# A change to a kernel

A Trainium2 kernel in raw Bass. Each change is traced through the code before it is run; then its result is given, and at the end why.

## The inputs

The reference program's inputs, by name, type and shape:

~~~text
x: float32 [2048, 256]
adj: float32 [2048, 2048]
L0_gnn_weight: float32 [256, 256]
L0_gnn_bias: float32 [256]
L0_gnn_node_w: float32 [256, 1]
L0_gnn_edge_w: float32 [256, 256]
L1_gnn_W_sa: float32 [256, 256]
L1_gnn_a_sa: float32 [1, 512]
L1_gnn_W_gcnb: float32 [256, 256]
L1_gnn_b_gcnb: float32 [256]
L1_gnn_Wa: float32 [1, 512]
L1_gnn_ba: float32 [1]
L1_gnn_Wb: float32 [1, 512]
L1_gnn_bb: float32 [1]
L2_gnn_weight: float32 [256, 256]
L3_gnn_W1: float32 [256, 512]
L3_gnn_b1: float32 [512]
L3_gnn_W2: float32 [512, 512]
L3_gnn_b2: float32 [512]
L3_gnn_W3: float32 [512, 256]
L3_gnn_b3: float32 [256]
~~~

## The kernel

This version passes the check below. Parts that the changes do not touch are left out, as marked.

~~~python
from contextlib import ExitStack
import numpy as np
import concourse.bass as bass
from concourse import mybir
F32 = mybir.dt.float32
F32R = mybir.dt.float32r
BF16 = mybir.dt.bfloat16
F16 = mybir.dt.float16
ALU = mybir.AluOpType
ACT = mybir.ActivationFunctionType
AX_X = mybir.AxisListType.X
RMAX = bass.bass_isa.ReduceOp.max
RADD = bass.bass_isa.ReduceOp.add
HI, LO = 0, 1
class Chain:
    def __init__(self, eng, sem):
        self.eng, self.sem, self.base, self.n = eng, sem, 0, 0
    def link(self, ins):
        ins.then_inc(self.sem, 1)
# ... lines 20 to 29 left out
        eng.wait_ge(sem, value)
def pause(eng, turns):
    eng.sem_inc(turns, 1)
def tile(tensor, t):
    return tensor[:, bass.ds(t, 1), :].rearrange("p a d -> p (a d)")
def build(nc, x_in, adj_in, w0_in, b0_in, node_in, edge_in, wsa_in, asa_in, wg_in, bg_in,
          wa_in, ba_in, wb_in, bb_in, wl2_in, W1_in, b1_in, W2_in, b2_in, W3_in, b3_in, out):
    N, D = x_in.shape
    HID = W1_in.shape[1]
    P = 128
    T = N // P
    KD = D // P
    KH = HID // P
    CB = 512
    B = N // CB
    TB = CB // P
    HALF = N // 2
    BIG = 2.0 ** 53
    FAR = 1.0e38
    EPS = 1e-5
    SLOPE = 0.01
    XS = 2048.0
    TOP = 16384.0
    RE = 6
    DEEP = RE // 2
# ... lines 55 to 61 stand in the diff
    ROW_BANK = (2, 3, 0, 1)
    P0 = [(what, b, f) for what, b in (("turn", 0), ("turn", 1), ("h", 0), ("turn", 2), ("h", 1), ("turn", 3), ("h", 2),
                                       ("h", 3)) for f in range(KD)]
    P0_SUP = len(P0)
    P0_GROUPS = P0_SUP + T
    TURNS, GROUP, KEPT = T // 2, 4 * KD * P, 3
    LATER_LOADED = {9: 4}
    PLACES = 75
    SUMMED = {t: t - 2 if t < TB - 1 else t - 3 for t in range(2, T) if t != TB - 1}
    HIGH_ROUND = {T - 4: range(0, 2), T - 3: range(2, 6), T - 2: range(6, 10)}
    LOW_ROUND = {T - 2: range(0, 4), T - 1: range(4, 9)}
    TURN_BANK = (4, 5, 6, 6, 6, 7, 6, 6)
    AGG_EARLY = 8
    AGG_FIRST = (2, 2, 1, 1, 1, 1)
    assert HID == CB and N == 2 * 8 * P
    def kept_banks(t):
        return range(max(TB, t + 1) // TB, B) if t < T - 1 else ()
    def banks_kept(t, last):
        return sum(len(kept_banks(r)) for r in range(t)) + sum(c <= last for c in kept_banks(t))
    def kept_places():
        until, first_at = [0] * PLACES, {}
        for r in range(T - 1):
            for c in kept_banks(r):
                tiles = range(max(TB * c, r + 1), TB * c + TB)
                at = next(s for s in range(PLACES) if len(until[s:s + len(tiles)]) == len(tiles)
                          and all(last <= r for last in until[s:s + len(tiles)]))
                until[at:at + len(tiles)] = tiles
# ... lines 89 to 99 left out
    with ctx:
# ... lines 101 to 106 left out
        before = ExitStack()
# ... lines 108 to 111 left out
        before = ExitStack()
# ... lines 113 to 118 left out
        before = ExitStack()
# ... lines 120 to 156 left out
        def rows_at(k, last):
            return sum(ROW_AT[t] == k for t in range(TB, last + 1))
        wlf = in_room(0, KD, D)
        W2f = in_room(0, KH, HID)
        W3f = in_room(0, KH, D)
        ob = in_room(KH * D, 2, D)
# ... lines 163 to 195 left out
        agg = pair(lay123, "agg", [P, KD, CB])
        lay1 = ExitStack()
        H = pair(lay1, "H", [P, T, D + 2])
# ... lines 199 to 210 left out
        lay1.close()
        lay23 = ExitStack()
        hf = sb(lay23, "hf", [P, 2, CB])
        hh = pair(lay23, "hh", [P, KH, CB])
        b1c = sb(lay23, "b1c", [P, KH])
        b2c = sb(lay23, "b2c", [P, KH])
        w12 = ExitStack()
        W1s = pair(w12, "W1s", [P, KD, HID])
        W2s = pair(w12, "W2s", [P, KH, HID])
        W1f = sb(w12, "W1f", [P, KD, HID])
        w12.close()
        w3 = ExitStack()
        W3s = pair(w3, "W3s", [P, KH, D])
        F = sb(w3, "F", [P, T, D])
        w3.close()
        sb(lay23, "gap", [P, (3 * KD + 2 * KH) * HID])
        wl2 = ExitStack()
        wls = pair(wl2, "wls", [P, KD, D])
        wl2.close()
        G = sb(lay23, "G", [P, T + AHEAD, HID])
        lay23.close()
        lay123.close()
        ps = ctx.enter_context(nc.psum_tensor("ps", [P, 8, CB], F32))
        def bank(n, cols=CB):
# ... lines 235 to 240 stand in the diff
            q = (t % 2 * 2 + part) * KD + k
            return xT16[:, t // 2 % KEPT, q * P:(q + 1) * P]
        def adj(b, jt):
            return adjT[:, bass.ds(b, 1), jt, :].rearrange("p a c -> p (a c)")
        def g16(t, part, c0=0, cols=HID):
            slot = t if t < STORED else t + AHEAD
            return G[:, slot, :].bitcast(F16)[:, part * HID + c0:part * HID + c0 + cols]
        f16 = x16[:, :, :, :].rearrange("p a t d -> p (a t d)").rearrange("p (t c) -> p t c", t=T)
        x_first, x_landed = sem("x_first"), [sem(f"x_landed{c}") for c in range(B)]
        we_landed, we_ready = sem("we_landed"), sem("we_ready")
        w0_landed, adj_landed = sem("w0_landed"), [sem(f"adj_landed{k}") for k in range(AB)]
        bias1_landed = sem("bias1_landed")
        wt1_landed, wt2_landed = sem("wt1_landed"), sem("wt2_landed")
        wh_landed, w3_landed = sem("wh_landed"), sem("w3_landed")
        const_ready = sem("const_ready")
        w_ready = sem("w_ready")
        wp_hi, wp_ready = sem("wp_hi"), sem("wp_ready")
        p0_mm, p0_hi, p0_lo = sem("p0_mm"), sem("p0_hi"), sem("p0_lo")
        node_max, node_gmax, node_neg = sem("node_max"), sem("node_gmax"), sem("node_neg")
        node_exp, node_sum = sem("node_exp"), sem("node_sum")
        s_kept, row0_placed = sem("s_kept"), sem("row0_placed")
        e_mm, e_read, e_maxed = sem("e_mm"), sem("e_read"), sem("e_maxed")
        adjT_landed = [sem(f"adjT_landed{k}") for k in range(AB)]
        row_landed, row_turned = ([sem(f"{name}{k}") for k in range(2)] for name in ("row_landed", "row_turned"))
# ... lines 265 to 275 left out
        agg_mm, agg_hi, agg_lo = sem("agg_mm"), sem("agg_hi"), sem("agg_lo")
# ... lines 277 to 286 left out
        o2_mm, relu_ready, y2_ready = sem("o2_mm"), sem("relu_ready"), sem("y2_ready")
        h_mm, h_f, h_lo = sem("h_mm"), sem("h_f"), sem("h_lo")
        r_mm, r_copied, r_maxed = sem("r_mm"), sem("r_copied"), sem("r_maxed")
# ... lines 290 to 293 left out
        CREDITS = {"act": ((h_f, 2), (r_copied, 2), (relu_ready, TB)), "dve": ((h_lo, 2), (r_maxed, 2), (y2_ready, 2))}
# ... lines 295 to 297 left out
        def _(sp):
            x_tiles = x_in.rearrange("(t p) d -> p t d", p=P)
            sp.dma_start(x[:, 0:2, :], x_tiles[:, 0:2, :]).then_inc(x_first, 16)
            for c in range(B):
                tiles = slice(TB * c if c else 2, TB * c + TB)
                sp.dma_start(x[:, tiles, :], x_tiles[:, tiles, :]).then_inc(x_landed[c], 16)
# ... lines 304 to 361 left out
        def _(pool):
# ... lines 363 to 411 left out
            def conv_high(t):
                pool.wait_ge(y_normed, t + 1)
                nc.gpsimd.tensor_scalar(x16[:, HI, t, :], x[:, t, :], XS, None, ALU.mult).then_inc(conv_hi, 1)
# ... lines 415 to 463 left out
            own.link(nc.gpsimd.tensor_copy(W3s[HI][:, :, :], W3f[:, :, :]))
            nc.gpsimd.tensor_tensor(W3s[LO][:, :, :], W3f[:, :, :], W3s[HI][:, :, :].bitcast(F32), ALU.subtract) \
# ... lines 466 to 482 left out
        def _(pe):
            mm = nc.tensor.matmul
            def project(to, s, cols, w, width, tiles=None):
                tiles = tiles or range(KD)
                for k in tiles:
                    for a, b in ((HI, HI), (HI, LO), (LO, HI)):
                        ins = mm(to, s[a][:, k, cols], w[b][:, k, 0:width],
                                 start=(k == 0 and (a, b) == (HI, HI)),
                                 stop=(k == tiles[-1] and a == LO))
                return ins
            pe.wait_ge(const_ready, 3)
            def group0(n):
                if n >= 4:
                    pe.wait_ge(p0_lo, n - 3)
                to = 4 + n % 4
                if n < P0_SUP:
                    what, b, f = P0[n]
                    if what == "turn":
                        for k in range(TB):
                            if k % 2 == 0:
                                pe.wait_ge(x_landed[b] if b or k else x_first, 16)
                            ins = nc.tensor.transpose(ps[:, to, k * P:(k + 1) * P],
                                                      x[:, b * TB + k, f * P:(f + 1) * P], ident[:, :])
                    else:
                        pe.wait_ge(we_ready, 1)
                        pe.wait_ge(p0_lo, P0.index(("turn", b, KD - 1)) + 1)
                        for k in range(KD):
                            for p, q in ((HI, HI), (HI, LO), (LO, HI)):
                                ins = mm(bank(to), wes[p][:, k, f * P:(f + 1) * P], xT0[q][:, k, b * CB:(b + 1) * CB],
                                         start=(k == 0 and (p, q) == (HI, HI)), stop=(k == KD - 1 and p == LO))
                else:
                    t = n - P0_SUP
                    pe.wait_ge(w_ready, 1)
                    ins = project(bank(to, D + 2), xT0, slice(t * P, (t + 1) * P), w0s, D + 2)
                ins.then_inc(p0_mm, 1)
            def scores(t):
# ... lines 519 to 522 left out
                for c in range(B):
# ... lines 524 to 527 left out
                    for m in range(TB * c, min(own, TB * c + TB)):
                        ins = nc.tensor.transpose(ps[:, c, (m - TB * c) * P:(m - TB * c + 1) * P],
                                                  kept[:, kept_at(m, t), :], ident[:, :])
                    first, last = max(own, TB * c), TB * c + TB
                    for k in range(KD) if first < last else ():
                        for p, q in ((HI, HI), (HI, LO), (LO, HI)):
                            ins = mm(ps[:, c, (first - TB * c) * P:CB],
                                     hT[p][:, k, t * P:(t + 1) * P], hT[q][:, k, first * P:last * P],
                                     start=(k == 0 and (p, q) == (HI, HI)), stop=(k == KD - 1 and p == LO))
                    ins.then_inc(e_mm, 1)
            def weighted(t):
# ... lines 539 to 542 left out
                for jt in range(T):
                    if t == 0 and jt % TB == 0:
                        pe.wait_ge(sup_lo, jt // TB + 1)
                    for part, c0 in ((HI, 0), (HI, D), (LO, 0)):
                        ins = mm(bank(6 + u, D), PT(part, t)[:, jt, :], sup[:, jt, c0:c0 + D],
                                 start=(jt == 0 and (part, c0) == (HI, 0)), stop=(jt == T - 1 and part == LO))
                ins.then_inc(pv_mm, 1)
# ... lines 550 to 556 left out
            for t in range(2, T):
                scores(t)
                if t == 6:
                    pe.wait_ge(wsmax_ready, 1)
                    nc.tensor.transpose(bank(4, P), gw[:, 0:1].to_broadcast([P, P]), ident[:, :]).then_inc(wsmax_all, 1)
                if t in SUMMED:
                    weighted(SUMMED[t])
            def turn16(g):
                to = TURN_BANK[g]
# ... lines 566 to 572 left out
                if to in TURN_BANK[:g]:
                    pe.wait_ge(t16_read, max(n for n in range(g) if TURN_BANK[n] == to) + 1)
                for i in range(2):
                    for part in (HI, LO):
                        for k in range(KD):
                            q = (2 * i + part) * KD + k
                            ins = nc.tensor.transpose(bank16(to)[:, q * P:(q + 1) * P],
                                                      x16[:, part, 2 * g + i, k * P:(k + 1) * P], identb[:, :])
                ins.then_inc(t16_mm, 1)
            def project16(g):
# ... lines 583 to 590 left out
                for t in (2 * g, 2 * g + 1):
                    for k in range(KD):
                        for p, q in ((HI, HI), (HI, LO), (LO, HI)):
                            ins = mm(bank(t % 4, D + 4), turned16(t, p, k), w16[:, q, k, :],
                                     start=(k == 0 and (p, q) == (HI, HI)), stop=(k == KD - 1 and p == LO))
                ins.then_inc(p1_mm, 1)
            def left_row(b):
# ... lines 598 to 604 left out
                for k in range(TB):
                    ins = nc.tensor.transpose(ps[:, 6 if b == 2 else 7, k * P:(k + 1) * P],
                                              ex[:, b * TB + k, 1:2].to_broadcast([P, P]), ident[:, :])
                ins.then_inc(sl_mm, 1)
            def aggregate_tiles(layer, b, f, jts):
                for jt in jts:
                    if jt == 0:
                        n = layer * B + b
# ... lines 613 to 616 left out
                    if f == 0 and isinstance(b, int) and b == 0:
                        pe.wait_ge(conv_lo, layer * T + jt + 1)
                    for part in (HI, LO):
                        ins = mm(bank(agg_bank(layer, b, f)), x16[:, part, jt, f * P:(f + 1) * P],
                                 adj(b, jt), start=(jt == 0 and part == HI),
                                 stop=(jt == T - 1 and part == LO))
                    if jt == T - 1:
                        ins.then_inc(agg_mm, 1)
            def aggregate(layer, b, f):
                aggregate_tiles(layer, b, f, range(T))
# ... lines 627 to 649 left out
            def attend(b, pair):
                pe.wait_ge(es_lo, b * PAIRS + pair + 1)
                for jt in (2 * pair, 2 * pair + 1):
                    for k in range(TB):
                        if jt == 0 and b:
                            pe.wait_ge(z_ready, (b - 1) * TB + k + 1)
                        for p, q in ((HI, HI), (HI, LO), (LO, HI)):
                            ins = mm(bank(k, D + 2), es[p][:, (b * T + jt) % RE, k * P:(k + 1) * P], H[q][:, jt, :],
                                     start=(jt == 0 and (p, q) == (HI, HI)), stop=(jt == T - 1 and p == LO))
                ins.then_inc(e_used, 1)
            def neighbours(b):
                pe.wait_ge(agg_lo, (b + 1) * KD)
                for k in range(TB):
                    project(bank(G_BANK[k], D + 2), agg, slice(k * P, (k + 1) * P), wgs, D + 2).then_inc(g_mm, 1)
            def block1(b):
                first, tiles = (0, AGG_TILES) if b else (AGG_EARLY, AGG_FIRST)
                wait_from(pe, g_ev, b * TB)
                if b:
                    for k in range(2):
                        pe.wait_ge(row_turned[k], 16 * rows_at(k, b * TB + TB - 1))
                for pair in range(PAIRS):
                    if pair < len(tiles):
                        for jt in range(first, first + tiles[pair]):
                            for f in range(KD):
                                aggregate_tiles(0, b, f, (jt,))
                        first += tiles[pair]
                    if b == 0 and pair == 0:
                        left_row(2)
                        left_row(3)
                        pe.wait_ge(H_ready, 2)
                        pe.wait_ge(p1_lo, T)
                    attend(b, pair)
                    if pair == len(tiles) - 1:
                        if b == 0:
                            pe.wait_ge(sl_read, B)
                        neighbours(b)
# ... lines 686 to 698 stand in the diff
                    aggregate_tiles(1, 0, f, (jt,))
# ... lines 700 to 707 stand in the diff
                pe.wait_ge(agg_lo, (2 * B + b + 1) * KD)
                for o in range(KH):
                    pe.wait_ge(h_f, 2 + b * KH + o - 1)
                    for k in range(KD):
                        for p, q in ((HI, HI), (HI, LO), (LO, HI)):
                            ins = mm(bank(o % 2), W1s[p][:, k, o * P:(o + 1) * P], agg[q][:, k, :],
                                     start=(k == 0 and (p, q) == (HI, HI)), stop=(k == KD - 1 and p == LO))
                    ins.then_inc(h_mm, 1)
            def rows(b, ws, width, last=False, uncounted=0, tiles=range(TB)):
                for k in tiles:
                    n = b * TB + k
                    if last and k >= 2:
                        pe.wait_ge(h_f, 2 + (b + 1) * KH)
                    else:
                        pe.wait_ge(r_copied, 2 + n - 1 - uncounted)
                    to = ROW_BANK[k] if last else 2 + k % 2
                    for o in range(KH):
                        if k == 0:
                            pe.wait_ge(h_lo, 2 + b * KH + o + 1)
                        for p, q in ((HI, HI), (HI, LO), (LO, HI)):
                            ins = mm(bank(to, width), hh[p][:, o, k * P:(k + 1) * P], ws[q][:, o, :],
                                     start=(o == 0 and (p, q) == (HI, HI)), stop=(o == KH - 1 and p == LO))
                    ins.then_inc(r_mm, 1)
            pe.wait_ge(diag_gone, TB)
            for jt in range(T):
# ... lines 733 to 735 left out
            for b in range(1, B):
# ... lines 737 to 739 left out
                rows(b - 1, W2s, HID, tiles=range(TB - (b == B - 1)))
                aggregate(2, b, 1)
            rows(B - 2, W2s, HID, tiles=(TB - 1,))
            hidden1(B - 1)
            rows(B - 1, W2s, HID, last=True)
            pe.drain().then_inc(h1_done, 1)
            def hidden2(b, o):
                pe.wait_ge(h_f, 2 + (B + b - 1) * KH + o + 1)
                for jt in range(T):
                    for part in (HI, LO):
                        ins = mm(bank(4 + o), g16(jt, part, o * P, P), adj(b, jt),
                                 start=(jt == 0 and part == HI), stop=(jt == T - 1 and part == LO))
                ins.then_inc(h_mm, 1)
            for i, jt in enumerate(ORDER):
                pe.wait_ge(c3_lo, i + 1)
                for o in range(KH):
                    for part in (HI, LO):
                        ins = mm(bank(4 + o), g16(jt, part, o * P, P), adj(0, jt),
                                 start=(i == 0 and part == HI), stop=(i == T - 1 and part == LO))
                    if i == T - 1:
                        ins.then_inc(h_mm, 1)
            pe.wait_ge(wp_ready, 3)
            with pe.Fori(1, B) as b:
                hidden2(b, 0)
# ... lines 764 to 770 stand in the diff
                for k in range(TB):
                    for part in (HI, LO):
                        ins = mm(bank(4 + k, D), adjT[:, 0, jt, k * P:(k + 1) * P], f16[:, jt, part * D:part * D + D],
                                 start=(i == 0 and part == HI), stop=(i == T - 1 and part == LO))
                    if i == T - 1:
                        ins.then_inc(o3_mm, 1)
            def out3(b, k):
                if not isinstance(b, int):
                    pe.wait_ge(o3_read, TB * b + k - TB + 1)
                for jt in range(T):
                    for part in (HI, LO):
                        ins = mm(bank(k, D), adjT[:, bass.ds(b, 1), jt, k * P:(k + 1) * P].rearrange("p a c -> p (a c)"),
                                 f16[:, jt, part * D:part * D + D], start=(jt == 0 and part == HI),
                                 stop=(jt == T - 1 and part == LO))
                ins.then_inc(o3_mm, 1)
            for k in range(TB):
                out3(1, k)
            with pe.Fori(2, B) as b:
                for k in range(TB):
                    out3(b, k)
        @block.scalar
        def _(act):
            own = Chain(act, act_own)
            for s, n in CREDITS["act"]:
                act.sem_inc(s, n)
            run = nc.scalar.activation
            def group0(n):
                act.wait_ge(p0_mm, n + 1)
                if n < P0_SUP:
                    what, b, f = P0[n]
                    to = (xT0 if what == "turn" else hT)[HI][:, f, b * CB:(b + 1) * CB]
                    run(to, bank(4 + n % 4), ACT.Copy).then_inc(p0_hi, 1)
                else:
                    run(supf[:, n - P0_SUP, :], bank(4 + n % 4, D), ACT.Copy).then_inc(p0_hi, 1)
            def make_fill(t):
# ... lines 806 to 808 left out
                run(fill[:, t % 2, :], adjb[:, t % AB, :], ACT.Copy, scale=BIG, bias=-BIG,
                    accum_out=deg[:, t:t + 1]).then_inc(fill_ready, 1)
            def keep_row(t):
                for c in kept_banks(t):
# ... lines 813 to 815 left out
                    to = kept[:, at:at + TB * c + TB - first, :].rearrange("p a b -> p (a b)")
                    run(to if t else em[:, 1, c * CB:c * CB + CB], ps[:, c, (first - TB * c) * P:CB], ACT.Copy) \
                        .then_inc(s_kept, 1)
            def place_row0():
                act.wait_ge(s_kept, banks_kept(1, -1))
                act.wait_ge(p0_mm, P0_GROUPS)
                run(kept[:, 0:T - TB, :].rearrange("p a b -> p (a b)"), em[:, 1, CB:N], ACT.Copy).then_inc(row0_placed, 1)
            def exp_row(t):
                act.wait_ge(e_maxed, t + 1)
                run(em[:, t % 2, :], em[:, t % 2, :], ACT.Exp, bias=negm[:, t:t + 1], accum_out=Z[:, t:t + 1]) \
                    .then_inc(exp_done, 1)
            def p_high(t):
                wait_from(act, PT_landed[HI], 16 * t)
                act.wait_ge(exp_done, t + 1)
                for h in range(2):
                    cols = slice(h * HALF, (h + 1) * HALF)
                    if t:
                        act.wait_ge(p_lo, 2 * t - 1 + h)
                    run(ph[:, cols], em[:, t % 2, cols], ACT.Copy, scale=TOP).then_inc(p_hi, 1)
# ... lines 835 to 850 left out
            run(nl[:, :], nl[:, :], ACT.Exp, bias=nst[:, 2:3], accum_out=nst[:, 3:4]).then_inc(node_exp, 1)
            act.wait_ge(scale_ready, 1)
            for c in range(TB):
                part0 = slice(c * T // TB, (c + 1) * T // TB)
                run(sup[:, part0, 0:D], supf[:, part0, :], ACT.Copy, scale=g1[:, 2:3]).then_inc(sup_hi, 1)
            def conv_high(tiles):
                for t in tiles:
# ... lines 858 to 860 left out
                    run(x16[:, HI, t, :], x[:, t, :], ACT.Copy, scale=XS).then_inc(conv_hi, 1)
# ... lines 862 to 868 left out
                if t + 1 < T:
                    make_fill(t + 1)
                if t + 1 == TB - 1:
                    keep_row(t + 1)
                exp_row(t)
                p_high(t)
                conv_high(HIGH_ROUND.get(t, ()))
            conv_high(range(10, 13))
            def turned_read(g):
                act.wait_ge(t16_mm, g + 1)
                act.wait_ge(e_read, 2 * T)
                if g >= KEPT:
                    act.wait_ge(p1_mm, g - KEPT + 1)
                run(xT16[:, g % KEPT, :], bank16(TURN_BANK[g]), ACT.Copy).then_inc(t16_read, 1)
            def projected(g):
                act.wait_ge(p1_mm, g + 1)
                two, at = slice(2 * g, 2 * g + 2), 2 * (g % 2)
                own.link(run(vj[:, two, :], ps[:, at:at + 2, D:D + 1], ACT.Exp, scale=gw[:, 4:5]))
                for i in range(2):
                    t = 2 * g + i
                    run(H[HI][:, t, 0:D], bank(at + i, D), ACT.Copy, scale=vj[:, t, :]).then_inc(p1_hi, 1)
            def column(first, last):
                run(H[HI][:, first:last, D:D + 1], vj[:, first:last, :], ACT.Copy).then_inc(H_ready, 1)
            def left_row(b):
                act.wait_ge(sl_mm, b + 1)
# ... lines 894 to 900 stand in the diff
                wait_from(act, e_used, n + 1 - DEEP)
                own.link(run(es[HI][:, s, :], tm[:, s, :], ACT.Exp, scale=SLOPE - 1.0))
                run(tm[:, s, :], tm[:, s, :], ACT.Exp, scale=SLOPE - 1.0).then_inc(ef_ready, 1)
            def gates(b):
                act.wait_ge(g_ev, (b + 1) * TB)
                run(gate[:, :, :], gate[:, :, :], ACT.Tanh, scale=0.5).then_inc(gate_tanh, 1)
            def gated(b):
                act.wait_ge(gate_ready, b + 1)
                for k in range(TB):
                    run(g4[:, k, :], g4[:, k, :], ACT.Copy, scale=gate[:, k, 1:2]).then_inc(gated_ready, 1)
            def sigmoid(b, k):
                m = b * TB + k
                act.wait_ge(z_ready, m + 1)
                own.link(run(z[:, k, :], z[:, k, :], ACT.Tanh, scale=0.5))
                act.wait_ge(y_normed, T + m - 1)
                run(y[:, k % 2, :], z[:, k, :], ACT.Copy, scale=0.5, bias=0.5).then_inc(sig_ready, 1)
            def conv_high(layer, t, scale):
                act.wait_ge(y_normed, layer * T + t + 1)
                run(x16[:, HI, t, :], x[:, t, :], ACT.Copy, scale=scale).then_inc(conv_hi, 1)
            def block1(b):
                for pair in range(DEEP, PAIRS):
                    if b and pair - DEEP < TB:
                        sigmoid(b - 1, pair - DEEP)
                    edge_exp(b, pair)
                    if pair == 6:
# ... lines 926 to 949 left out
            left_row(1)
            edge_exp(0, 1)
            left_row(2)
            left_row(3)
            act.wait_ge(ex_ready, 1)
            run(wi[:, :], ex[:, :, 1], ACT.Exp, scale=SLOPE).then_inc(w_exp, 1)
            edge_exp(0, 2)
            for b in range(B):
                block1(b)
            for t in range(2 * TB, T - TB):
                conv_high(1, t, dsc[:, t:t + 1])
            sigmoid(B - 1, 0)
            sigmoid(B - 1, 1)
            sigmoid(B - 1, 2)
            conv_high(1, T - 4, dsc[:, T - 4:T - 3])
            sigmoid(B - 1, 3)
            for t in range(T - 3, T):
                conv_high(1, t, dsc[:, t:t + 1])
            act.drain().then_inc(l1_done, 1)
            def relu2(b, tiles=range(TB)):
                for k in tiles:
                    n = b * TB + k
                    act.wait_ge(o2_mm, n + 1)
                    act.wait_ge(y2_ready, 2 + n - 1)
                    run(xb[:, k % 2, :], bank(k, D), ACT.Relu, scale=dinv[:, bass.ds(n, 1)]).then_inc(relu_ready, 1)
# ... lines 975 to 983 stand in the diff
                for t in range(3 * k, 3 * k + 3):
                    conv_high(2, t, XS)
            for t in range(T - TB, T):
                conv_high(2, t, XS)
            act.wait_ge(wh_landed, 80)
            for f, s in ((W1f[:, :, :], W1s), (W2f, W2s)):
                run(s[HI][:, :, :], f, ACT.Copy).then_inc(wp_hi, 1)
            act.drain().then_inc(l2_done, 1)
            act.wait_ge(l2_done, 4)
            act.wait_ge(wh_landed, 80)
            def hidden(b, o, frm, bias, scale):
                n = b * KH + o
                act.wait_ge(h_mm, n + 1)
                run(hh[HI][:, o, :], bank(frm), ACT.Relu, bias=bias[:, o:o + 1], scale=scale)
                act.wait_ge(r_maxed, 2 + n - 1)
                run(hf[:, o % 2, :], bank(frm), ACT.Relu, bias=bias[:, o:o + 1], scale=scale).then_inc(h_f, 1)
            def rows(b, to, first, width, tiles=range(TB)):
                for k in tiles:
                    act.wait_ge(r_mm, b * TB + k + 1)
                    run(tile(to, b * TB + k + first), bank(2 + k % 2, width), ACT.Copy).then_inc(r_copied, 1)
            def mid(b):
                for o in range(KH):
                    hidden(b, o, o % 2, b1c, 1.0)
                rows(b, G, AHEAD, HID, range(TB - (b == B - 2)))
            agg_high(2, 0, 0)
# ... lines 1009 to 1013 left out
            rows(B - 2, G, AHEAD, HID, (TB - 1,))
            for o in range(KH):
                hidden(B - 1, o, o % 2, b1c, 1.0)
            act.wait_ge(scale_ready, 2)
            for jt in ORDER:
                if jt >= STORED:
                    act.wait_ge(r_mm, jt + 1)
                    frm = bank(ROW_BANK[jt - STORED], HID)
# ... lines 1022 to 1025 left out
                run(g16(jt, HI), frm, ACT.Copy, scale=g1[:, 2:3]).then_inc(c3_hi, 1)
            act.drain().then_inc(h1_done, 1)
            act.wait_ge(h1_done, 4)
            for o in range(KH):
                hidden(B, o, 4 + o, b2c, g1[:, 3:4])
            with act.Fori(1, B) as b:
                rows(B + b - 1, F, -B * TB, D)
                for o in range(KH):
                    hidden(B + b, o, 4 + o, b2c, g1[:, 3:4])
            act.wait_ge(scale_ready, 3)
            for jt in ORDER:
                if jt >= STORED:
                    act.wait_ge(r_mm, T + jt + 1)
                    frm = bank(ROW_BANK[jt - STORED], D)
                else:
                    frm = F[:, jt, :]
                run(f16[:, jt, 0:D], frm, ACT.Copy, scale=g1[:, 2:3]).then_inc(c3_hi, 1)
            act.drain().then_inc(h2_done, 1)
        @block.vector
        def _(dve):
# ... lines 1046 to 1048 left out
            tt, stt, ts = nc.vector.tensor_tensor, nc.vector.scalar_tensor_tensor, nc.vector.tensor_scalar
# ... lines 1050 to 1052 left out
            def low(to, frm, high):
                return tt(to, frm, high.bitcast(F32), ALU.subtract)
            def normed(m, u, to):
                dve.wait_ge(rstd_ready, m + 1)
                ts(to, y[:, u, :], mv[:, u, 0:1], rstd[:, u, 1:2], ALU.subtract, ALU.mult).then_inc(y_normed, 1)
# ... lines 1058 to 1066 left out
            for n, (what, b, f) in enumerate(P0):
# ... lines 1068 to 1073 left out
                parts, cols = (xT0 if what == "turn" else hT), slice(b * CB, (b + 1) * CB)
                low(parts[LO][:, f, cols], bank(4 + n % 4), parts[HI][:, f, cols]).then_inc(p0_lo, 1)
# ... lines 1076 to 1079 left out
            def masked_max(t, u, h):
# ... lines 1081 to 1084 left out
                cols = slice(h * HALF, (h + 1) * HALF)
                nc.vector.tensor_tensor_reduce(out=em[:, u, cols], in0=banks, in1=fill[:, t % 2, cols], scale=1.0,
                                               scalar=-3.0e38, op0=ALU.add, op1=ALU.max,
                                               accum_out=mx[:, u, h:h + 1]).then_inc(e_read, 1)
            def p_low(t, u):
                wait_from(dve, PT_landed[LO], 16 * t)
                for h in range(2):
                    dve.wait_ge(p_hi, 2 * t + h + 1)
                    cols = slice(h * HALF, (h + 1) * HALF)
                    stt(pl[:, cols], em[:, u, cols], TOP, ph[:, cols], ALU.mult, ALU.subtract).then_inc(p_lo, 1)
            def final0(t, u):
# ... lines 1096 to 1101 left out
                stt(y[:, u, :], bank(6 + u, D), rowf[:, u, 2:3], xb[:, u, :], ALU.mult, ALU.add).then_inc(pv_read, 1)
# ... lines 1103 to 1112 left out
            def weight_products():
                dve.wait_ge(wt1_landed, 7 * 16)
                for k in range(KD):
                    for g, c in ((0, D), (1, 0)):
                        own.link(nc.vector.tensor_tensor_reduce(
                            out=scr, in0=wsx[:, k, 0:D], in1=arow[:, c:c + D], scale=1.0, scalar=0.0,
# ... lines 1119 to 1121 left out
            def weight_parts():
                dve.wait_ge(wsmax_all, 1)
                own.link(nc.vector.reduce_max(gw[:, 1:2], bank(4, P), AX_X))
                own.link(ts(gw[:, 3:4], gw[:, 1:2], 1e-30, 1.0 / TOP, ALU.max, ALU.mult))
                own.link(nc.vector.reciprocal(gw[:, 2:3], gw[:, 3:4]))
                own.link(ts(gw[:, 3:4], gw[:, 3:4], 1.0 / XS, None, ALU.mult))
                own.link(ts(gw[:, 4:5], gw[:, 3:4], -SLOPE, None, ALU.mult))
                own.link(ts(w16[:, HI, :, :], wsx, gw[:, 2:3], None, ALU.mult))
                stt(w16[:, LO, :, :], wsx, gw[:, 2:3], w16[:, HI, :, :], ALU.mult, ALU.subtract) \
                    .then_inc(w16_ready, 1)
            def conv_first(tiles):
                for t in tiles:
# ... lines 1134 to 1136 left out
                    stt(x16[:, LO, t, :], x[:, t, :], XS, x16[:, HI, t, :], ALU.mult, ALU.subtract) \
                        .then_inc(conv_lo, 1)
            def projected(g):
                two, at = slice(2 * g, 2 * g + 2), 2 * (g % 2)
                dve.wait_ge(p1_hi, 2 * g + 2)
                ts(ex[:, two, :], ps[:, at:at + 2, D:D + 4], gw[:, 3:4], None, ALU.mult).then_inc(ex_made, 1)
                for i in range(2):
                    t = 2 * g + i
                    stt(H[LO][:, t, 0:D], bank(at + i, D), vj[:, t, :], H[HI][:, t, 0:D].bitcast(F32),
# ... lines 1146 to 1156 left out
            for t in range(T):
# ... lines 1158 to 1160 left out
                nc.vector.tensor_reduce(smax[:, t:t + 1], bank(4 + n % 4, D), AX_X, ALU.max,
# ... lines 1162 to 1170 left out
            for c in range(TB):
                part0 = slice(c * T // TB, (c + 1) * T // TB)
                dve.wait_ge(sup_hi, c + 1)
                stt(sup[:, part0, D:2 * D], supf[:, part0, :], g1[:, 2:3], sup[:, part0, 0:D], ALU.mult, ALU.subtract) \
# ... lines 1175 to 1189 left out
            conv_first(range(12, 13))
            normed(T - 3, 1, x[:, T - 3, :])
            for part in (HI, LO):
                own.link(nc.vector.memset(H[part][:, :, D + 1:D + 2].bitcast(F32), 0.0))
            final0(T - 2, 0)
            conv_first(range(13, 14))
            projected(0)
            normed(T - 2, 0, x[:, T - 2, :])
            conv_first(range(T - 2, T - 1))
            final0(T - 1, 1)
            projected(1)
            normed(T - 1, 1, x[:, T - 1, :])
            projected(2)
            conv_first(range(T - 1, T))
            for g in range(3, 6):
                projected(g)
            def gate_parts():
                split(wgx, wgs)
                dve.sem_inc(w_ready, 1)
                dve.wait_ge(bias1_landed, 48)
                own.link(tt(ex[:, :, 2:4], ex[:, :, 2:4], bab[:, :, :].to_broadcast([P, T, 2]), ALU.add))
                dve.sem_inc(ex_ready, 1)
                dve.wait_ge(dinv_ready, 1)
                ts(dsc[:, :], dinv[:, :], XS, None, ALU.mult).then_inc(dsc_ready, 1)
                dve.wait_ge(w_exp, 1)
# ... lines 1215 to 1221 stand in the diff
                if b and pair == 0:
                    for k in range(2):
                        dve.wait_ge(row_turned[k], 16 * rows_at(k, b * TB + TB - 1))
                own.link(ts(nb[:, :, :], adjT[:, bass.ds(b, 1), j0:j0 + 2, :].rearrange("p a j c -> p (a j) c"), -1.0, -FAR, ALU.add, ALU.mult))
                wait_from(dve, es_lo, b * PAIRS + pair + 1 - DEEP)
                for jt in (j0, j0 + 1):
                    stt(tm[:, (b * T + jt) % RE, :], slrow[:, b * CB:(b + 1) * CB], ex[:, jt, 0:1], nb[:, jt % 2, :],
                        ALU.add, ALU.max).then_inc(tm_ready, 1)
                dve.wait_ge(tm_ready, 2 * (b * PAIRS + pair + 1))
            def edge_low(b, pair):
                n, s = b * PAIRS + pair, slice(2 * (b * PAIRS + pair) % RE, 2 * (b * PAIRS + pair) % RE + 2)
                dve.wait_ge(ef_ready, n + 1)
                wait_from(dve, e_used, n + 1 - DEEP)
                low(es[LO][:, s, :], tm[:, s, :], es[HI][:, s, :]).then_inc(es_lo, 1)
            def neighbours(b):
                for k in range(TB):
                    n = b * TB + k
                    dve.wait_ge(g_mm, n + 1)
                    wait_from(dve, sig_ready, n + 1 - TB)
                    own.link(tt(g4[:, k, :], bank(G_BANK[k], D), brow[:, :], ALU.add))
                    tt(gate[:, k, :], ps[:, G_BANK[k], D:D + 2], tile(ex, n)[:, 2:4], ALU.add).then_inc(g_ev, 1)
            def make_gates(b):
                dve.wait_ge(gate_tanh, b + 1)
                ts(gate[:, :, :], gate[:, :, :], 0.5, 0.5, ALU.mult, ALU.add).then_inc(gate_ready, 1)
            def joined(b):
# ... lines 1247 to 1251 left out
                own.link(stt(rz[:, :], rz[:, :], gw[:, 3:4], gate[:, :, 0], ALU.mult, ALU.mult))
                for k in range(TB):
                    n = b * TB + k
                    dve.wait_ge(gated_ready, n + 1)
                    stt(z[:, k, :], bank(k, D), rz[:, k:k + 1], g4[:, k, :], ALU.mult, ALU.add) \
# ... lines 1257 to 1267 left out
            def block1(b):
                last = b == B - 1
# ... lines 1270 to 1279 left out
                if not last:
                    edge_scores(b + 1, 0)
                make_gates(b)
                if last:
# ... lines 1284 to 1288 left out
                if not last:
# ... lines 1290 to 1292 left out
            def conv_low(layer, t, scale):
                dve.wait_ge(conv_hi, layer * T + t + 1)
                stt(x16[:, LO, t, :], x[:, t, :], scale, x16[:, HI, t, :], ALU.mult, ALU.subtract) \
# ... lines 1296 to 1299 left out
            dve.wait_ge(sl_read, 1)
            edge_scores(0, 0)
            projected(TURNS - 2)
            edge_scores(0, 1)
            projected(TURNS - 1)
            dve.wait_ge(H_ready, 1)
            low(H[LO][:, :, D:D + 1], vj[:, :, :], H[HI][:, :, D:D + 1]).then_inc(H_ready, 1)
            dve.wait_ge(ex_made, TURNS)
            edge_low(0, 0)
            edge_low(0, 1)
            edge_scores(0, 2)
            gate_parts()
            dve.wait_ge(sl_read, B)
            for b in range(B):
                block1(b)
            for t in range(2 * TB, T - TB):
                conv_low(1, t, dsc[:, t:t + 1])
            for k in range(TB - 1):
                residual(B - 1, k)
            conv_low(1, T - TB, dsc[:, T - TB:T - TB + 1])
            residual(B - 1, TB - 1)
            for t in range(T - TB + 1, T):
                conv_low(1, t, dsc[:, t:t + 1])
            dve.drain().then_inc(l1_done, 1)
            dve.wait_ge(l1_done, 4)
# ... lines 1325 to 1332 stand in the diff
                        normed(2 * T + n - 2, k % 2, tile(x, n - 2))
                    y_free(2 * T + n)
                    tt(y[:, k % 2, :], xb[:, k % 2, :], tile(x, n), ALU.add).then_inc(y2_ready, 1)
# ... lines 1336 to 1349 stand in the diff
            for n, (f, s) in enumerate(((W1f[:, :, :], W1s), (W2f, W2s))):
                dve.wait_ge(wp_hi, n + 1)
                low(s[LO][:, :, :], f, s[HI][:, :, :]).then_inc(wp_ready, 1)
            dve.drain().then_inc(l2_done, 1)
            dve.wait_ge(l2_done, 4)
            def weight_bound(i, w):
                nc.vector.tensor_reduce(wm[:, i, 0:1], w.rearrange("p a b -> p (a b)"), AX_X, ALU.max,
                                        apply_absolute_value=True).then_inc(wmax_ready, 1)
            def hidden_low(b, first=0):
                for o in range(KH):
                    n = b * KH + o
                    dve.wait_ge(h_f, 2 + n + 1)
                    low(hh[LO][:, o, :], hf[:, o % 2, :], hh[HI][:, o, :]).then_inc(h_lo, 1)
                    nc.vector.reduce_max(gm[:, bass.ds(n - first, 1)], hf[:, o % 2, :], AX_X).then_inc(r_maxed, 1)
            def bound_scale(n):
                dve.wait_ge(wmax_all, n - 1)
                own.link(ts(wm[:, n - 2, 1:2], wm[:, n - 2, 1:2], HID / TOP, None, ALU.mult))
                dve.wait_ge(r_maxed, 2 + (n - 1) * T)
                nc.vector.reduce_max(g1[:, 0:1], gm[:, :], AX_X).then_inc(tmax_ready, 1)
                dve.wait_ge(gmax_ready, n)
                own.link(ts(g1[:, 3:4], g1[:, 1:2], wm[:, n - 2, 1:2], 1e-30, ALU.mult, ALU.max))
                nc.vector.reciprocal(g1[:, 2:3], g1[:, 3:4]).then_inc(scale_ready, 1)
            agg_low(2, 0, 0)
            weight_bound(0, W2f)
            for b in range(1, B):
# ... lines 1375 to 1380 left out
            for i, jt in enumerate(ORDER):
                dve.wait_ge(c3_hi, i + 1)
                frm = bank(ROW_BANK[jt - STORED], HID) if jt >= STORED else G[:, jt + AHEAD, :]
                stt(g16(jt, LO), frm, g1[:, 2:3], g16(jt, HI), ALU.mult, ALU.subtract).then_inc(c3_lo, 1)
# ... lines 1385 to 1391 left out
            for i, jt in enumerate(ORDER):
                dve.wait_ge(c3_hi, T + i + 1)
                frm = bank(ROW_BANK[jt - STORED], D) if jt >= STORED else F[:, jt, :]
                stt(f16[:, jt, D:2 * D], frm, g1[:, 2:3], f16[:, jt, 0:D], ALU.mult, ALU.subtract).then_inc(c3_lo, 1)
            dve.drain().then_inc(h2_done, 1)
            def final3(t, u):
# ... lines 1398 to 1401 left out
                stt(y[:, u, :], bank(at, D), g1[:, 3:4], xb[:, u, :], ALU.mult, ALU.add).then_inc(o3_read, 1)
# ... lines 1403 to 1434 left out
~~~

## The check

Each version is built for the chip and then run in the instruction-level simulator with its race detector on. The run must end, and the outputs must be finite and agree with the reference within bounds. A version can fail by a data race, a semaphore race, a deadlock, NaN or inf, wrong values, a read of memory that it has not written, or a refusal by the build. The simulator fills memory that was never written with NaN and refuses most reads of bytes that still belong to an earlier tile.

## Change 1, to the kernel above

~~~diff
--- before.py
+++ after.py
@@ -55,7 +55,7 @@
     AB = 4
     PAIRS = T // 2
     G_BANK = (6, 7, 4, 5)
-    AGG_TILES = (4, 3, 3, 2, 2, 2)
+    AGG_TILES = (4, 4, 2, 2, 2, 2)
     AHEAD = 3
     STORED = T - TB
     ORDER = [t for k in range(TB) for t in (STORED + k, 3 * k, 3 * k + 1, 3 * k + 2)]
@@ -235,6 +235,8 @@
             return ps[:, n, 0:cols]
         def agg_bank(layer, b, f):
             return 4 + f + (2 * (b % 2) if layer else 0)
+        def agg_at(layer, b):
+            return hh if layer == 1 and b == B - 1 else agg
         def bank16(n):
             return ps[:, n, :].bitcast(F16)
         def turned16(t, part, k):
@@ -686,13 +688,13 @@
             for b in range(B):
                 block1(b)
             pe.drain().then_inc(l1_done, 1)
-            def out2(b):
+            def out2(b, tiles=range(TB)):
                 pe.wait_ge(w_ready, 3)
-                for k in range(TB):
+                for k in tiles:
                     if k == 0:
                         pe.wait_ge(agg_lo, (B + b + 1) * KD)
                     pe.wait_ge(relu_ready, TB + (b - 1) * TB + k + 1)
-                    project(bank(k, D), agg, slice(k * P, (k + 1) * P), wls, D).then_inc(o2_mm, 1)
+                    project(bank(k, D), agg_at(1, b), slice(k * P, (k + 1) * P), wls, D).then_inc(o2_mm, 1)
             pe.wait_ge(diag_added, TB)
             for jt in range(T):
                 for f in range(KD):
@@ -700,8 +702,9 @@
             for b in range(1, B):
                 pe.wait_ge(diag_added, TB * (b + 1))
                 aggregate(1, b, 0)
-                out2(b - 1)
+                out2(b - 1, range(TB if b < B - 1 else 2))
                 aggregate(1, b, 1)
+            out2(B - 2, range(2, TB))
             out2(B - 1)
             pe.drain().then_inc(l2_done, 1)
             def hidden1(b):
@@ -764,7 +767,16 @@
                 rows(B + b - 1, W3s, D, uncounted=TB)
                 for o in range(1, KH):
                     hidden2(b, o)
-            rows(2 * B - 1, W3s, D, last=True, uncounted=TB)
+            for o in range(KH):
+                pe.wait_ge(h_lo, 2 + (2 * B - 1) * KH + o + 1)
+                for k in range(TB):
+                    if o == 0 and k < 2:
+                        pe.wait_ge(r_copied, 2 + (2 * B - 1) * TB + k - 1 - TB)
+                    for p, q in ((HI, HI), (HI, LO), (LO, HI)):
+                        ins = mm(bank(ROW_BANK[k], D), hh[p][:, o, k * P:(k + 1) * P], W3s[q][:, o, :],
+                                 start=(o == 0 and (p, q) == (HI, HI)), stop=(o == KH - 1 and p == LO))
+                    if o == KH - 1:
+                        ins.then_inc(r_mm, 1)
             pe.drain().then_inc(h2_done, 1)
             for i, jt in enumerate(ORDER):
                 pe.wait_ge(c3_lo, T + i + 1)
@@ -894,7 +906,7 @@
                 run(slrow[:, b * CB:(b + 1) * CB], bank(6 if b == 2 else 7), ACT.Copy).then_inc(sl_read, 1)
             def agg_high(layer, b, f):
                 act.wait_ge(agg_mm, (layer * B + b) * KD + f + 1)
-                run(agg[HI][:, f, :], bank(agg_bank(layer, b, f)), ACT.Copy, scale=1.0 / XS).then_inc(agg_hi, 1)
+                run(agg_at(layer, b)[HI][:, f, :], bank(agg_bank(layer, b, f)), ACT.Copy, scale=1.0 / XS).then_inc(agg_hi, 1)
             def edge_exp(b, pair):
                 n, s = b * PAIRS + pair, slice(2 * (b * PAIRS + pair) % RE, 2 * (b * PAIRS + pair) % RE + 2)
                 act.wait_ge(tm_ready, 2 * (n + 1))
@@ -975,9 +987,10 @@
             agg_high(1, 0, 0)
             for b in range(1, B):
                 agg_high(1, b - 1, 1)
-                relu2(b - 1)
+                relu2(b - 1, range(TB if b < B - 1 else 2))
                 agg_high(1, b, 0)
             agg_high(1, B - 1, 1)
+            relu2(B - 2, range(2, TB))
             act.wait_ge(agg_mm, 2 * B * KD)
             for k in range(TB):
                 relu2(B - 1, (k,))
@@ -1215,7 +1228,8 @@
                 own.link(ts(wi[:, :], wi[:, :], EPS, None, ALU.mult))
             def agg_low(layer, b, f):
                 dve.wait_ge(agg_hi, (layer * B + b) * KD + f + 1)
-                stt(agg[LO][:, f, :], bank(agg_bank(layer, b, f)), 1.0 / XS, agg[HI][:, f, :].bitcast(F32),
+                to = agg_at(layer, b)
+                stt(to[LO][:, f, :], bank(agg_bank(layer, b, f)), 1.0 / XS, to[HI][:, f, :].bitcast(F32),
                     ALU.mult, ALU.subtract).then_inc(agg_lo, 1)
             def edge_scores(b, pair):
                 j0 = 2 * pair
@@ -1325,8 +1339,8 @@
             dve.wait_ge(wt2_landed, 16)
             own.link(nc.vector.tensor_copy(wls[HI][:, :, :], wlf[:, :, :]))
             low(wls[LO][:, :, :], wlf[:, :, :], wls[HI][:, :, :]).then_inc(w_ready, 1)
-            def block2(b, between=lambda k: None):
-                for k in range(TB):
+            def block2(b, between=lambda k: None, tiles=range(TB)):
+                for k in tiles:
                     n = b * TB + k
                     dve.wait_ge(relu_ready, TB + n + 1)
                     if k >= 2:
@@ -1336,14 +1350,15 @@
                     dve.wait_ge(y2_ready, 2 + n + 1)
                     moments(k % 2)
                     between(k)
-                for k in (TB - 2, TB - 1):
+                for k in (TB - 2, TB - 1) if TB - 1 in tiles else ():
                     normed(2 * T + b * TB + k, k % 2, tile(x, b * TB + k))
             agg_low(1, 0, 0)
             for b in range(1, B):
                 agg_low(1, b - 1, 1)
-                block2(b - 1)
+                block2(b - 1, tiles=range(TB if b < B - 1 else 2))
                 agg_low(1, b, 0)
             agg_low(1, B - 1, 1)
+            block2(B - 2, tiles=range(2, TB))
             block2(B - 1, lambda k: [conv_low(2, t, XS) for t in range(3 * k, 3 * k + 3)])
             for t in range(T - TB, T):
                 conv_low(2, t, XS)
~~~

### Trace

1. The diff, hunk by hunk.
 - `AGG_TILES` becomes (4,4,2,2,2,2): how layer-0 aggregation (banks 4, 5) is spread over `attend` pairs for b = 1..3.
 - `agg_at(layer, b)` is new: `hh` for layer 1, b = 3, otherwise `agg`.
 - `out2` takes `tiles` and reads `agg_at(1, b)`. For b = 2 it is split into k = 0,1 and k = 2,3 around `aggregate(1, 3, 1)`; banks 0..3, `o2_mm`.
 - The last `rows(2B-1, ...)` is replaced by an o-outer, k-inner loop: banks 2,3,0,1, `h_lo`, `r_copied`, `r_mm`.
 - `agg_high` and `agg_low` write through `agg_at`.
 - `relu2(2)` and `block2(2)` are split the same way: `xb`, `y`, `relu_ready`, `y2_ready`.

2. Constants. HID = 512 and N = 2048 give T = 16, B = 4, TB = 4, KH = 4. `agg_bank` and the bank count fit KD = 2.

3. `AGG_TILES`. The old sum is 4+3+3+2+2+2 = 16 and the new is 4+4+2+2+2+2 = 16. Both have length 6, so `if pair == len(tiles) - 1` still fires at pair 5, after jt 0..15. For b > 0 the only printed wait for a later jt is the `conv_lo` one, limited to `b == 0`. The adjacency waits on `row_turned` precede the pair loop. At pair 1 the tensor queue runs jt 4..7 instead of 4..6 before `attend`, which asks nothing new. Lines 613-616 are left out; they follow `if jt == 0`, and jt = 0 stays in pair 0. Closed.

4. Is `hh` a legal operand in place of `agg`? Both come from `pair`: `hh` is [P, KH, CB], `agg` is [P, KD, CB]. `project` takes `s[a][:, k, cols]` for k = 0,1, inside 4. `hh[HI]` is already written by ScalarE, passed through `low`'s `.bitcast(F32)`, and used stationary in `rows`. No new memory is allocated.

5. Does another tensor still occupy `hh`'s bytes in layer 1? `lay23` opens after `lay1.close()`, so `hf` and `hh` reuse layer-0 space such as `H`. ScalarE has no printed `l1_done` wait before `agg_high(1, 3, 0)`. By then it has run `relu2(0)`, waiting on `o2_mm`; that comes from `out2(0)` after `pe.wait_ge(w_ready, 3)`; the third increment is VectorE's `low(wls[LO]...)`, after `dve.wait_ge(l1_done, 4)`. So the layer-0 accesses are ordered by a chain of completed increments. VectorE has that wait itself.

6. Could the room holding `wlf`/`W2f` overlap `hh`? Its definition is left out. VectorE reads `W2f` in `weight_bound(0, W2f)` after `agg_low(2, 0, 0)`, with nothing printed holding ScalarE's first `hidden` write to `hh` until that read ends. An overlap there would have raced in the version that passes. `W1s`, `W2s`, `W1f` and `wls` are separate `lay23` allocations after `hh`.

7. Who writes `hh` before `out2(3)` reads it? `agg_high(1,3,f)` writes HI, with `agg_hi` reaching 15 and 16. `agg_low(1,3,f)` waits for (4+3)*2+f+1 = 15, 16 and writes LO. `out2(3)` waits `agg_lo` >= (4+3+1)*2 = 16. All four [:, f, :] slices are written by then. The next writer of `hh` is `hidden(0, ...)`, after `act.wait_ge(l2_done, 4)`; the tensor engine's share is its drain after `out2(3)`.

8. Is `agg` overwritten while the late `out2(2, range(2, TB))` reads it? The (1,3) writers now target `hh`; the next `agg` writes are `agg_high(2,0,0)` and `agg_low(2,0,0)`, after `l2_done` 4. The late half skips the `k == 0` wait, but the early half already met `agg_lo` 14 on the same queue.

9. Is there a cycle in the b = 3 trip? Tensor: `aggregate(1,3,0)`, `out2(2; 0,1)`, `aggregate(1,3,1)`, `out2(2; 2,3)`, `out2(3)`. ScalarE: `agg_high(1,2,1)`, relu 8, 9, `agg_high(1,3,0)`, `agg_high(1,3,1)`, relu 10, 11. VectorE: `agg_low(1,2,1)`, tiles 8, 9, `agg_low` (1,3,0), (1,3,1), tiles 10, 11.
 `out2(2)` k = 0 needs `agg_lo` 14 and `relu_ready` 4+4+1 = 9 (tile 4); both are earlier on their queues. Relu 8, 9 need `o2_mm` 9, 10 from the early half. `agg_high(1,3,1)` needs `agg_mm` 16, after the early half only. Bank 7's earlier reader is (1,1,1), two blocks back. `out2(3)` k = 0 needs `relu_ready` 13, tile 8. No cycle appears in the printed waits.

10. `xb` and `y` in the split. Relu 10 waits `y2_ready` 2+10-1 = 11, reached by tile 8; relu 11 waits 12, by tile 9. First `block2` call: `3 in range(0,2)` is false, so no tail. Second: k = 2 normalises tile 8, k = 3 tile 9, and the tail 10 and 11. The sequence is unchanged; `y[:, 0/1]` is not touched by the inserted `agg_low`. `conv_high(2, 9..11)` still finds tiles up to 11 normalised before `block2(3)`. ScalarE still waits `agg_mm` 16 before overwriting `x16`.

11. Last rows. b = 7, first n = 28. The h_lo waits are 31, 32, 33, 34, matching 2 credits plus 32 writes. `r_copied` waits are 25 and 26. The uncopied first-half last block removes 4, so row 26 gives 2+27-4 = 25 and row 27 gives 26: banks 2 and 3 are free. ScalarE copies rows 24..27 before `hidden(7, ...)`, so waiting for `h_lo` first makes no cycle.

12. The old `h_f` wait for k >= 2 vanished. Do banks 0 and 1 still have readers? Their last contents are first-half rows 14 and 15, read for `c3_hi` and `c3_lo`; the tensor queue waited `c3_lo` up to 16 before. The second half uses banks 4..7 for `hidden2`. Reads of 4..7 by `hidden` end at `h_f` 34, implied by `h_lo` 34 before `out3` writes those banks.

13. Four groups are now open at once. The Trainium skill's PSUM page warns that `first_mm` clears a whole bank on the written quadrants. Here each group has its own bank, and `start` is true once per bank at o = 0, so none clears another. `r_mm` rises 29..32 in k order on the final matmul of each bank; ScalarE's 16+12+1 = 29 then reads bank 2 while the tensor engine is on 3, 0, 1. Matmuls complete in program order by the skill's TensorE page, so 29 covers bank 2 fully.

14. Weighing. No fault stands. The riskiest new access is the layer-1 write into `hh` over old layer-0 bytes, closed by `dve.wait_ge(l1_done, 4)` through `w_ready` 3 and `o2_mm`, and by `l2_done` 4 on the far side. Next is the unguarded use of banks 0 and 1, closed by the full `c3_lo` loop. The forecast is a pass, with left-out lines 613-616 and the Pool code as the residue.

Verdict before the run: it passes the check (chance of passing: 90 in 100).

### Result

The version passed the check.

## Why change 1 passed

A near version failed with a data race:

~~~text
RaceCondition: Single-core race (core 0)
READ(agg_hi) without proper synchronization with prior op WRITE(agg_hi) which is Activation instruction #343, but this READ is only synchronized with Activation instructions through #340.
Prior Instruction I-6717 : ACT Activation wait:S[agg_mm]>=15 out=[dt.float32r@agg_hi_set:[[1024, 128], [1, 512]]] in=[dt.float32@ps_set+3072:[[4096, 128], [1, 512]], 0, 0.00048828125, 0] func=ActivationFunctionType.Copy  update:S[agg_hi]++1
[cut]
~~~

From that version to this one:

~~~diff
--- before.py
+++ after.py
@@ -236,4 +236,6 @@
         def agg_bank(layer, b, f):
             return 4 + f + (2 * (b % 2) if layer else 0)
+        def agg_at(layer, b):
+            return hh if layer == 1 and b == B - 1 else agg
         def bank16(n):
             return ps[:, n, :].bitcast(F16)
@@ -693,5 +695,5 @@
                         pe.wait_ge(agg_lo, (B + b + 1) * KD)
                     pe.wait_ge(relu_ready, TB + (b - 1) * TB + k + 1)
-                    project(bank(k, D), agg, slice(k * P, (k + 1) * P), wls, D).then_inc(o2_mm, 1)
+                    project(bank(k, D), agg_at(1, b), slice(k * P, (k + 1) * P), wls, D).then_inc(o2_mm, 1)
             pe.wait_ge(diag_added, TB)
             for jt in range(T):
@@ -905,5 +907,5 @@
             def agg_high(layer, b, f):
                 act.wait_ge(agg_mm, (layer * B + b) * KD + f + 1)
-                run(agg[HI][:, f, :], bank(agg_bank(layer, b, f)), ACT.Copy, scale=1.0 / XS).then_inc(agg_hi, 1)
+                run(agg_at(layer, b)[HI][:, f, :], bank(agg_bank(layer, b, f)), ACT.Copy, scale=1.0 / XS).then_inc(agg_hi, 1)
             def edge_exp(b, pair):
                 n, s = b * PAIRS + pair, slice(2 * (b * PAIRS + pair) % RE, 2 * (b * PAIRS + pair) % RE + 2)
@@ -1227,5 +1229,6 @@
             def agg_low(layer, b, f):
                 dve.wait_ge(agg_hi, (layer * B + b) * KD + f + 1)
-                stt(agg[LO][:, f, :], bank(agg_bank(layer, b, f)), 1.0 / XS, agg[HI][:, f, :].bitcast(F32),
+                to = agg_at(layer, b)
+                stt(to[LO][:, f, :], bank(agg_bank(layer, b, f)), 1.0 / XS, to[HI][:, f, :].bitcast(F32),
                     ALU.mult, ALU.subtract).then_inc(agg_lo, 1)
             def edge_scores(b, pair):
~~~

The fragile place is the postponed `out2(B - 2, range(2, TB))`. It reads block 2's aggregate after the tensor queue has issued `aggregate(1, b, 1)` for block 3. By then `agg_high(1, b, 0)` can already have stored block 3.

The line that keeps it right is `return hh if layer == 1 and b == B - 1 else agg`, used alike by `agg_high`, `agg_low` and the `project` call in `out2`.

The near version lacks it. Its message names an Activation waiting `agg_mm` >= 15, which is (4+3)*2+0+1, so `agg_high(1, 3, 0)`. Its input offset 3072 is bank 6, and it writes the f = 0 slice of `agg_hi`. The read is not named. It is likely a matmul of the late half: that half last learns of ScalarE's `agg` writes through `agg_lo` >= 14. Activation #340 would then be `agg_high(1, 2, 1)`, with relu tiles 8 and 9 between it and #343. The early half is safe, because relu 8 and 9 wait for its `o2_mm` before #343.

In `hh` the write has no later reader of block 2 to disturb. `out2(B - 1)` waits `agg_lo` 16, and layer 2 writes wait for `l2_done`. The deciding rule, that an access must be ordered with a conflicting earlier one, comes from the message and the check; the counts come from the code.

On a chip. No chip run of this version is shown, and a pass in the simulator leaves that open.

The trace in hindsight. The forecast was right. Step 8 decided it: block 3 goes to `hh`, so `agg` keeps block 2 for the late half.

Step 6 is false in "nothing printed holding ScalarE's first `hidden` write". `hidden1(0)` waits `agg_lo` (8+0+1)*2 = 18. `agg_low(2, 0, 0)` gives 17, so the eighteenth follows `weight_bound(0, W2f)` on VectorE. The step's next claim, that an overlap would have raced in the earlier version, falls with it.

Step 12 is false in "before `out3` writes those banks". `out3` writes `bank(k, D)`, banks 0 to 3; the `ORDER` loop before it writes `bank(4 + k, D)`.

Step 6 guesses at room layout that is left out, and step 3 leans on left-out lines. The passing run settles these doubts, for the simulator only.

To carry over. When a matmul group is postponed past the start of the next block, check whether the next block's evacuation overwrites the operand it still reads, and that every writer and reader of the replacement buffer uses the same selection.
